# A change to a kernel

A Trainium2 kernel in Tile. Each change is traced through the code before it is run; then its result is given, and at the end why.

## The inputs

From the reference program:

~~~python
kernel_name = 'mk_conv_preact_d1_conv_nchw512_2eafdf'
def setup_inputs(seed: int = 0):
    np.random.seed(seed)
    _w = jnp.asarray
    def _rec_inputs():
        import jax
        import jax.numpy as jnp
        _gk = jax.random.key(seed)
        x = -0.0002928 + 1 * jax.random.normal(jax.random.fold_in(_gk, 1), (8, 512, 32, 32), jnp.float32)
        return x
    x = _rec_inputs()
    def _L0_conv_setup():
        import jax, jax.numpy as jnp
        import numpy as np
        B, C1, C2, N, F, HEADS, E = (8, 512, 512, 2, 32, 4, 0.5)
        C = int(C2 * E)
        HD = C // HEADS
        BN_EPS = 0.001
        def conv2d(x, w, pad):
            return jax.lax.conv_general_dilated(x, w, (1, 1), [(pad, pad), (pad, pad)], dimension_numbers=('NCHW', 'OIHW', 'NCHW'))
        def bn_eval(x, p):
            g, b, m, v = p
            s = (g / jnp.sqrt(v + BN_EPS))[:, None, None]
            return (x - m[:, None, None]) * s + b[:, None, None]
        def cbs(x, w, p, pad):
            return jax.nn.silu(bn_eval(conv2d(x, w, pad), p))
        def bot_attention(x, qkv_w, rw, rh):
            b, c, h, w = x.shape
            hw = h * w
            qkv = conv2d(x, qkv_w, 0).reshape(b, 3, HEADS, HD, hw)
            q, k, v = (qkv[:, 0], qkv[:, 1], qkv[:, 2])
            r = (rw + rh).reshape(1, HEADS, HD, hw)
            logits = jnp.einsum('bhdi,bhdj->bhij', q, k + r) * HD ** (-0.5)
            a = jax.nn.softmax(logits, axis=-1)
            out = jnp.einsum('bhij,bhdj->bhdi', a, v)
            return out.reshape(b, c, h, w)
        key = jax.random.key(seed)
        ks = iter(jax.random.split(key, 32))
        def nrm(shape, s=0.05):
            return jax.random.normal(next(ks), shape, jnp.float32) * s
        def bnp(cc):
            return jnp.stack([1.0 + 0.1 * jax.random.normal(next(ks), (cc,), jnp.float32), 0.1 * jax.random.normal(next(ks), (cc,), jnp.float32), 0.1 * jax.random.normal(next(ks), (cc,), jnp.float32), 0.5 + jax.random.uniform(next(ks), (cc,), jnp.float32)])
        return {'x': jax.random.normal(next(ks), (B, C1, F, F), jnp.float32), 'cv1_w': nrm((2 * C, C1, 1, 1)), 'cv1_bn': bnp(2 * C), 'cv2_w': nrm((C2, (2 + N) * C, 1, 1)), 'cv2_bn': bnp(C2), 'm_cv1_w': nrm((N, C, C, 3, 3)), 'm_cv1_bn': jnp.stack([bnp(C) for _ in range(N)]), 'm_qkv_w': nrm((N, 3 * C, C, 1, 1)), 'm_rw': jax.random.normal(next(ks), (N, 1, HEADS, HD, 1, F), jnp.float32), 'm_rh': jax.random.normal(next(ks), (N, 1, HEADS, HD, F, 1), jnp.float32), 'm_cv2_w': nrm((N, C, C, 1, 1)), 'm_cv2_bn': jnp.stack([bnp(C) for _ in range(N)])}
    _L0_conv_all = _L0_conv_setup()
    _L0_conv_in = {k: v for k, v in _L0_conv_all.items() if k in ('cv1_w', 'cv1_bn', 'cv2_w', 'cv2_bn', 'm_cv1_w', 'm_cv1_bn', 'm_qkv_w', 'm_rw', 'm_rh', 'm_cv2_w', 'm_cv2_bn', )}
    del _L0_conv_all
    return {
        "x": x,
        "L0_conv_cv1_w": _L0_conv_in["cv1_w"],
        "L0_conv_cv1_bn": _L0_conv_in["cv1_bn"],
        "L0_conv_cv2_w": _L0_conv_in["cv2_w"],
        "L0_conv_cv2_bn": _L0_conv_in["cv2_bn"],
        "L0_conv_m_cv1_w": _L0_conv_in["m_cv1_w"],
        "L0_conv_m_cv1_bn": _L0_conv_in["m_cv1_bn"],
        "L0_conv_m_qkv_w": _L0_conv_in["m_qkv_w"],
        "L0_conv_m_rw": _L0_conv_in["m_rw"],
        "L0_conv_m_rh": _L0_conv_in["m_rh"],
        "L0_conv_m_cv2_w": _L0_conv_in["m_cv2_w"],
        "L0_conv_m_cv2_bn": _L0_conv_in["m_cv2_bn"],
    }
~~~

## The kernel

This version passes the check below. Parts that the changes do not touch are left out, as marked.

~~~python
from contextlib import ExitStack
from types import SimpleNamespace
import concourse.bass as bass
import concourse.tile as tile
from concourse import mybir
from concourse._compat import with_exitstack
from concourse.bass import ts
from concourse.masks import make_identity
F32 = mybir.dt.float32
I32 = mybir.dt.int32
AF = mybir.ActivationFunctionType
ALU = mybir.AluOpType
AX = mybir.AxisListType
PSUM = bass.MemoryType.PSUM
PE = mybir.EngineType.PE
P = 128
BN_EPS = 1e-3
GN_EPS = 1e-5
GROUP = 16
HD = 64
SUM_MAX, SUM_MIN = 1e18, 1e-18
@with_exitstack
# ... lines 23 to 38 left out
):
    nc = tc.nc
    B, C1, HW = x.shape
    C2 = out.shape[1]
    N, C = m_cv1_w.shape[:2]
    F = m_rw.shape[2]
    NX = C1 // P
    NM = C // P
    NO = C2 // P
    NJ = HW // P
    HALF = 512
    NH = HW // HALF
    ROWS = HALF // F
    SCALE = HD**-0.5
    NPOS = 6
    NT = F // 4
    const = ctx.enter_context(tc.tile_pool(name="const", bufs=1))
    fast = ctx.enter_context(ExitStack())
    act = fast.enter_context(tc.tile_pool(name="act", bufs=1))
    def load_x(pool, b, c, bufs):
        xt = pool.tile([P, HW], F32, tag="x", name="x", bufs=bufs)
        src = x[b, ts(c, P), :] if isinstance(b, int) else x[bass.ds(b, 1), ts(c, P), :][0]
        nc.sync.dma_start(xt, src)
        return xt
    xs = [load_x(act, 0, c, NX) for c in range(NX)]
    def ring(shape, name):
        return const.tile(shape, F32, tag="u", name=name, bufs=4)
    def load_w1():
        w = ring([P, NX, 2 * C], "w1")
        nc.sync.dma_start(w, cv1_w.rearrange("(k p) o -> p k o", p=P))
        return w
    def load_w2():
        nk = (2 + N) * NM // 2
        ws = [ring([P, nk, C2], f"w2_{i}") for i in range(2)]
        for i, w in enumerate(ws):
            nc.sync.dma_start(w, cv2_w[ts(i, nk * P), :].rearrange("(k p) o -> p k o", p=P))
        return ws
    w1 = load_w1()
    bn_chunks = []
    def bn_slot(src, n):
        at = len(bn_chunks)
        for c in range(n):
            bn_chunks.append(src[ts(c, P), :])
        return at
    bn_cv1 = bn_slot(cv1_bn, NX)
    bn_m1 = [bn_slot(m_cv1_bn[n], NM) for n in range(N)]
    bn_m2 = [bn_slot(m_cv2_bn[n], NM) for n in range(N)]
    bn_cv2 = bn_slot(cv2_bn, NO)
    NBN = len(bn_chunks)
    bnp = const.tile([P, NBN, 4], F32, name="bnp")
    for i, src in enumerate(bn_chunks):
        nc.gpsimd.dma_start(bnp[:, i, :], src)
    qkv_sb = const.tile([P, N, NM, 3 * C], F32, name="qkv_sb")
    m2_sb = const.tile([P, N, NM, C], F32, name="m2_sb")
    rw_sb = const.tile([P, N, NM, F], F32, name="rw_sb")
    rh_sb = const.tile([P, N, NM, F], F32, name="rh_sb")
    def load_bottleneck(n):
        nc.sync.dma_start(qkv_sb[:, n], m_qkv_w[n].rearrange("(k p) o -> p k o", p=P))
        nc.sync.dma_start(rw_sb[:, n], m_rw[n].rearrange("(k p) f -> p k f", p=P))
        nc.sync.dma_start(rh_sb[:, n], m_rh[n].rearrange("(k p) f -> p k f", p=P))
        nc.sync.dma_start(m2_sb[:, n], m_cv2_w[n].rearrange("(k p) o -> p k o", p=P))
    ident = const.tile([P, P], F32, name="ident")
    make_identity(nc, ident)
    ones = const.tile([P, HD], F32, name="ones")
    nc.gpsimd.memset(ones, 1.0)
    gmat = const.tile([P, P // GROUP, GROUP], F32, name="gmat")
# ... lines 105 to 114 left out
    mhalf = const.tile([P, max(NBN, NX)], F32, name="mhalf")
    nc.gpsimd.memset(mhalf, -0.5)
    ypad = []
    for n in range(N + 1):
        yp = const.tile([P, NM, F + 2, F], F32, name=f"ypad{n}")
        for c in range(NM):
            nc.gpsimd.memset(yp[:, c, 0, :], 0.0)
            nc.gpsimd.memset(yp[:, c, F + 1, :], 0.0)
        ypad.append(yp)
    sh = const.tile([P, NBN], F32, name="sh")
    bh = const.tile([P, NBN], F32, name="bh")
    rstd = const.tile([P, NBN], F32, name="rstd")
    nc.vector.tensor_scalar(rstd, bnp[:, :, 3], BN_EPS, None, ALU.add)
    nc.gpsimd.tensor_tensor(rstd, rstd, mhalf[:, :NBN], ALU.pow)
    nc.vector.scalar_tensor_tensor(sh, bnp[:, :, 0], 0.5, rstd, ALU.mult, ALU.mult)
    nc.vector.tensor_tensor(bh, bnp[:, :, 2], sh, ALU.mult)
    nc.vector.scalar_tensor_tensor(bh, bnp[:, :, 1], 0.5, bh, ALU.mult, ALU.subtract)
    for at in bn_m1:
        nc.vector.tensor_scalar(sh[:, at : at + NM], sh[:, at : at + NM], 1 / 24, None, ALU.mult)
    u_dram = [
        [[tc.dram_tile([P, NPOS, 3, P], F32, name=f"u{n}{oc}{k}") for k in range(NM)] for oc in range(NM)]
        for n in range(N)
    ]
    def make_u(n, oc, k):
        raw = act.tile([P, 9, P], F32, tag="pt", name="raw", bufs=3)
        nc.sync.dma_start(raw, m_cv1_w[n, ts(k, P), :, ts(oc, P)])
        g0, g1, g2 = (raw[:, 3 * r : 3 * r + 3, :] for r in range(3))
        u = ring([P, NPOS, 3, P], "u_new")
        tmp = act.tile([P, 3, 3, P], F32, tag="wt", name="u_tmp", bufs=1)
        even, odd, wide = tmp[:, 0], tmp[:, 1], tmp[:, 2]
        nc.scalar.mul(u[:, 0], g0, 6.0)
        nc.scalar.mul(u[:, 5], g2, 24.0)
        nc.scalar.mul(odd, g1, -4.0)
        nc.vector.tensor_tensor(even, g0, g2, ALU.add)
        nc.vector.scalar_tensor_tensor(u[:, 1], even, -4.0, odd, ALU.mult, ALU.add)
        nc.vector.scalar_tensor_tensor(u[:, 2], even, -4.0, odd, ALU.mult, ALU.subtract)
        nc.vector.scalar_tensor_tensor(wide, g2, 4.0, g0, ALU.mult, ALU.add)
        nc.vector.scalar_tensor_tensor(u[:, 3], g1, 2.0, wide, ALU.mult, ALU.add)
        nc.vector.scalar_tensor_tensor(u[:, 4], g1, -2.0, wide, ALU.mult, ALU.add)
        nc.gpsimd.dma_start(u_dram[n][oc][k], u)
        return u
    def load_u(n, oc, k):
        u = ring([P, NPOS, 3, P], "u")
        nc.sync.dma_start(u, u_dram[n][oc][k])
        return u
    NSUM = B * N * NM * NH
    QP = 2 * HALF // P
    sums_all = const.tile([P, NSUM, QP], F32, name="sums_all")
    def img(ap):
        return ap.rearrange("p (h w) -> p h w", w=F)
    def inner(yp, c, half):
        return yp[:, c, 1 + half * ROWS : 1 + (half + 1) * ROWS, :].rearrange("p h w -> p (h w)")
    def stages(act, small, ps_big, ps_av, n_pt):
        def silu_parts(ps, k):
            h = act.tile([P, HALF], F32, tag="h", name="h", bufs=2)
            t = act.tile([P, HALF], F32, tag="t", name="t", bufs=2)
            nc.scalar.activation(h, ps, AF.Identity, scale=sh[:, k : k + 1], bias=bh[:, k : k + 1])
            nc.scalar.activation(t, h, AF.Tanh)
            return h, t
        def silu(dst, ps, k):
            h, t = silu_parts(ps, k)
            nc.vector.scalar_tensor_tensor(dst, t, 1.0, h, ALU.add, ALU.mult)
        def conv1x1(w_of, rhs_of, nk, ks=None, ps=None):
            if ps is None:
                ps = ps_big.tile([P, NH, HALF], F32, tag="big", name="ps")
            for k in range(nk) if ks is None else ks:
                for half in range(NH):
                    nc.tensor.matmul(
                        ps[:, half, :], w_of(k), rhs_of(k, half), start=(k == 0), stop=(k == nk - 1)
                    )
            return ps
        def rows_in(yp, k):
            v = act.tile([P, NPOS, NT, F + 2], F32, tag="pt", name="v_in", bufs=n_pt)
            nc.gpsimd.memset(v[:, :, :, 0:1], 0.0)
            nc.gpsimd.memset(v[:, :, :, F + 1 : F + 2], 0.0)
            tmp = act.tile([P, 3, NT, 2, F], F32, tag="wt", name="w_tmp", bufs=1)
            y = yp[:, k]
            def rows(a, n=1, step=1):
                return bass.AP(
                    tensor=y.tensor, offset=y[:, a : a + 1, :].offset,
                    ap=[y.ap[0], [4 * F, NT], [step * F, n], [1, F]],
                )
            def flat(ap):
                return ap.rearrange("p t a w -> p t (a w)")
            ba, ec, g = tmp[:, 0], tmp[:, 1], tmp[:, 2]
            nc.vector.scalar_tensor_tensor(
                flat(ba), flat(rows(1, 2)), -4.0, flat(rows(3, 2)), ALU.mult, ALU.add
            )
            nc.vector.tensor_tensor(flat(ec), flat(rows(3, 2)), flat(rows(1, 2)), ALU.subtract)
            nc.vector.tensor_tensor(g, rows(0, 2, 5), rows(2, 2), ALU.subtract)
            def to(pos):
                return v[:, pos, :, 1 : F + 1]
            stt, tt = nc.vector.scalar_tensor_tensor, nc.vector.tensor_tensor
            b_, a_, e_, c_, g0, g1 = ba[:, :, 0], ba[:, :, 1], ec[:, :, 0], ec[:, :, 1], g[:, :, 0], g[:, :, 1]
            tt(to(1), a_, b_, ALU.add)
            tt(to(2), a_, b_, ALU.subtract)
            stt(to(3), e_, 2.0, c_, ALU.mult, ALU.add)
            stt(to(4), e_, -2.0, c_, ALU.mult, ALU.add)
            stt(to(0), g0, 4.0, c_, ALU.mult, ALU.add)
            stt(to(5), e_, -4.0, g1, ALU.mult, ALU.add)
            return v
        def rows_out(dst, mid, end):
            m24 = act.tile([P, 2, NT * F], F32, tag="rs", name="m24", bufs=2)
            nc.scalar.copy(m24, mid[:, 1::2, :])
            sd = act.tile([P, 2, 2, NT * F], F32, tag="acc", name="sd", bufs=2)
            nc.vector.tensor_tensor(sd[:, :, 0], mid[:, 0::2, :], m24, ALU.add)
            nc.vector.tensor_tensor(sd[:, :, 1], mid[:, 0::2, :], m24, ALU.subtract)
            s_, d_, big_s, big_d = sd[:, 0, 0], sd[:, 0, 1], sd[:, 1, 0], sd[:, 1, 1]
            ends = act.tile([P, 2, NT * F], F32, tag="rs", name="ends", bufs=2)
            nc.vector.tensor_tensor(ends, end, sd[:, 0], ALU.add)
            def to(r):
                return dst.rearrange("p (t r w) -> p t r w", r=4, w=F)[:, :, r, :]
            def tiles(ap):
                return ap.rearrange("p (t w) -> p t w", w=F)
            stt = nc.vector.scalar_tensor_tensor
            nc.vector.tensor_tensor(to(0), tiles(ends[:, 0]), tiles(big_s), ALU.add)
            stt(to(1), tiles(big_d), 2.0, tiles(d_), ALU.mult, ALU.add)
            stt(to(2), tiles(big_s), 4.0, tiles(s_), ALU.mult, ALU.add)
            stt(to(3), tiles(big_d), 8.0, tiles(ends[:, 1]), ALU.mult, ALU.add)
        def gn_stats(mv, c, xt):
            st = small.tile([P, NH, 6], F32, tag="st", name="st")
            for half in range(NH):
                nc.vector.bn_stats(st[:, half, :], xt[:, ts(half, HALF)])
            nc.vector.bn_aggr(mv[:, c, :], st.rearrange("p a b -> p (a b)"))
        def gn_mean(mv):
            ps = ps_big.tile([P, NX], F32, tag="big", name="gm_ps")
            nc.tensor.matmul(ps, gmat, mv[:, :, 0], start=True, stop=True)
            gm = small.tile([P, NX], F32, tag="gm", name="gm")
            dev = small.tile([P, NX], F32, tag="dev", name="dev")
            nc.vector.tensor_copy(gm, ps)
            nc.vector.tensor_tensor(dev, mv[:, :, 0], gm, ALU.subtract)
            nc.vector.tensor_tensor(dev, dev, dev, ALU.mult)
            nc.vector.tensor_tensor(dev, dev, mv[:, :, 1], ALU.add)
            return gm, dev
        def gn_rstd(dev):
            ps = ps_big.tile([P, NX], F32, tag="big", name="gv_ps")
            nc.tensor.matmul(ps, gmat, dev, start=True, stop=True)
            gr = small.tile([P, NX], F32, tag="gr", name="gr")
            nc.vector.tensor_scalar(gr, ps, GN_EPS, None, ALU.add)
            nc.gpsimd.tensor_tensor(gr, gr, mhalf[:, :NX], ALU.pow)
            return gr
        def group_norm(xts):
            mv = small.tile([P, NX, 2], F32, tag="mv", name="mv", bufs=2)
            def stats(cs):
                for c in cs:
                    gn_stats(mv, c, xts[c])
            def apply(cs, gm, gr):
                for c in cs:
                    last = nc.vector.tensor_scalar(
                        xts[c], xts[c], gm[:, c : c + 1], gr[:, c : c + 1], ALU.subtract, ALU.mult
                    )
                return last
            stats(range(NX // 2))
            yield
            stats(range(NX // 2, NX))
            gm, dev = gn_mean(mv)
            yield
            gr = gn_rstd(dev)
            apply(range(NX // 2), gm, gr)
            yield
            yield apply(range(NX // 2, NX), gm, gr)
        def project(n, z):
            q = act.tile([P, NM, HW], F32, tag="q", name="q")
            kr = act.tile([P, NM, HW], F32, tag="k", name="kr")
            vT = act.tile([P, NJ, C], F32, tag="v", name="vT")
# ... lines 280 to 296 left out
            for j0 in range(0, NJ, per):
                ps = ps_big.tile([P, per, C], F32, tag="big", name="v_ps")
# ... lines 299 to 309 left out
        def attention_fast(n, z, at, behind):
            q, kr, vT = project(n, z)
            ao = act.tile([P, NM, HW], F32, tag="z", name="ao")
            groups = [(c, half) for c in range(NM) for half in range(NH)]
            steps = [(g, j) for g in range(len(groups)) for j in range(NJ)]
            PAIR = 2
            pairs = [steps[i : i + PAIR] for i in range(0, len(steps), PAIR)]
            pts, accs, avs = {}, {}, {}
            def logits(pair):
                g, j0 = pair[0]
                c, half = groups[g]
                pt = act.tile([P, PAIR, 2, HALF], F32, tag="pt", name="pt", bufs=n_pt)
                pts[pair[0]] = pt
                for i, (_, j) in enumerate(pair):
                    ps = ps_big.tile([P, 2, HALF], F32, tag="big", name="l_ps")
# ... lines 325 to 333 left out
                if j0 == 0:
                    accs[g] = act.tile([P, 2, HALF], F32, tag="acc", name="acc", bufs=2)
# ... lines 336 to 339 left out
            def times_v(pair):
# ... lines 341 to 343 left out
                if j0 == 0:
                    avs[g] = ps_av.tile([P, 2, HALF], F32, tag="av", name="av_ps")
# ... lines 346 to 359 left out
            def sums(g):
                ps = ps_big.tile([P, 2, HALF], F32, tag="big", name="s_ps")
# ... lines 362 to 370 left out
                rows = [act.tile([P, HALF], F32, tag=t, name="s_row", bufs=2) for t in ("h", "t")]
# ... lines 372 to 376 left out
            def total(g, s_dram):
                cs = small.tile([P, 2, QP], F32, tag="cs", name="cs", bufs=2)
                nc.sync.dma_start(cs, s_dram.rearrange("k h (i r) -> (h i) k r", r=QP))
                nc.vector.tensor_tensor(sums_all[:, at + g, :], cs[:, 0], cs[:, 1], ALU.add)
                return sums_all[:, at + g, :]
            def spread(g, s_dram):
                rs = act.tile([P, HALF], F32, tag="rs", name="rs", bufs=2)
                rc = small.tile([P, QP], F32, tag="rc", name="rc", bufs=2)
                nc.vector.reciprocal(rc, total(g, s_dram))
                r_dram = tc.dram_tile([2, HALF], F32, name=f"r_dram{at + g}")
                nc.sync.dma_start(r_dram.rearrange("h (i r) -> (h i) r", r=QP), rc)
                for hd in range(2):
                    nc.sync.dma_start(
                        rs[hd * HD : (hd + 1) * HD, :], r_dram[hd : hd + 1, :].to_broadcast([HD, HALF])
                    )
                return rs
            def scale(g, rs):
                c, half = groups[g]
                dst = ao[:, c, ts(half, HALF)]
                nc.vector.tensor_tensor(dst, dst, rs, ALU.mult)
            NQ = NJ // PAIR
# ... lines 398 to 422 left out
            rs = act.tile([P, HALF], F32, tag="rs", name="rs", bufs=2)
# ... lines 424 to 427 left out
        def attention_general(n, z):
            IB = 256
            NIB = HW // IB
            NIC = IB // P
            q, kr, vT = project(n, z)
            ao = act.tile([P, NM, HW], F32, tag="z", name="ao")
            for c in range(NM):
                for ib in range(NIB):
                    sums = small.tile([P, NIC, 2], F32, tag="sums", name="sums")
                    pts = [act.tile([P, NJ, IB], F32, tag="pt", name="gpt", bufs=n_pt) for _ in range(2)]
                    for ic in range(NIC):
                        i0 = ib * IB + ic * P
                        for hd in range(2):
                            r = slice(hd * HD, (hd + 1) * HD)
                            ps = ps_big.tile([P, NH, HALF], F32, tag="big", name="l_ps")
                            for half in range(NH):
                                nc.tensor.matmul(
                                    ps[:, half, :], q[r, c, i0 : i0 + P], kr[r, c, ts(half, HALF)],
                                    start=True, stop=True,
                                )
                            nm = small.tile([P, 1], F32, tag="nm", name="nm")
                            flat = ps.rearrange("p a b -> p (a b)")
                            nc.vector.tensor_reduce(nm, flat, AX.X, ALU.max, negate=True)
                            nc.vector.tensor_scalar(nm, nm, SCALE, None, ALU.mult)
                            e = act.tile([P, HW], F32, tag="e", name="e", bufs=1)
                            nc.scalar.activation(
                                e, flat, AF.Exp, bias=nm, scale=SCALE, accum_out=sums[:, ic, hd : hd + 1]
                            )
                            for g in range(0, NJ, 4):
                                tp = ps_av.tile([P, 4, P], F32, tag="av", name="tp")
                                for j in range(4):
                                    nc.tensor.transpose(tp[:, j, :], e[:, ts(g + j, P)], ident)
                                nc.vector.tensor_copy(pts[hd][:, g : g + 4, ts(ic, P)], tp)
                    ri = small.tile([P, NIC, 2], F32, tag="ri", name="ri")
                    nc.vector.reciprocal(ri, sums)
                    rb = small.tile([P, NIC, 2, HD], F32, tag="rb", name="rb", bufs=2)
                    nc.gpsimd.tensor_copy(rb, ri.unsqueeze(3).to_broadcast([P, NIC, 2, HD]))
                    ps = ps_av.tile([P, 2, IB], F32, tag="av", name="av_ps")
                    for ic in range(NIC):
                        nc.tensor.matmul(
                            ps[:, 1, ts(ic, P)], rb[:, ic].rearrange("p a b -> p (a b)"), ident,
                            start=True, stop=True,
                        )
                    for hd in range(2):
                        for j in range(NJ):
                            o = c * P + hd * HD
                            nc.tensor.matmul(
                                ps[hd * HD : (hd + 1) * HD, 0, :], vT[:, j, o : o + HD], pts[hd][:, j, :],
                                start=(j == 0), stop=(j == NJ - 1),
                            )
                    rs = small.tile([P, IB], F32, tag="rs", name="rs", bufs=2)
                    nc.scalar.copy(rs, ps[:, 1, :])
                    nc.vector.tensor_tensor(ao[:, c, ts(ib, IB)], ps[:, 0, :], rs, ALU.mult)
            return ao
        def cv1(w, xts, y0, y1, ocs):
            for oc in ocs:
                ps = conv1x1(lambda k: w[:, k, ts(oc, P)], lambda k, half: xts[k][:, ts(half, HALF)], NX)
                for half in range(NH):
                    dst = y0[:, oc, ts(half, HALF)] if oc < NM else inner(y1, oc - NM, half)
                    silu(dst, ps[:, half, :], bn_cv1 + oc)
        def conv3x3(n, vs, u_of):
            z = act.tile([P, NM, HW], F32, tag="z", name="z")
            for oc in range(NM):
                us = [u_of(oc, k) for k in range(NM)]
                mid = ps_big.tile([P, 4, NT * F], F32, tag="big", name="c3_mid")
                if oc % 2 == 0:
                    end = ps_av.tile([P, 2, NT * F], F32, tag="av", name="c3_end")
                else:
                    end = ps_big.tile([P, 2, NT * F], F32, tag="big", name="c3_end")
                for pos in (1, 2, 3, 4, 0, 5):
                    dst = mid[:, pos - 1, :] if 0 < pos < 5 else end[:, pos // 5, :]
                    for i in range(NM * 3):
                        k, dx = divmod(i, 3)
                        nc.tensor.matmul(
                            dst, us[k][:, pos, dx, :], vs[k][:, pos, :, dx : dx + F],
                            start=(i == 0), stop=(i == NM * 3 - 1),
                        )
                rows_out(z[:, oc, :], mid, end)
                k = bn_m1[n] + oc
                for half in range(NH):
                    part = z[:, oc, ts(half, HALF)]
                    t = act.tile([P, HALF], F32, tag="t", name="t", bufs=2)
                    nc.scalar.activation(t, part, AF.Tanh, scale=sh[:, k : k + 1], bias=bh[:, k : k + 1])
                    nc.vector.tensor_scalar(
                        part, part, sh[:, k : k + 1], bh[:, k : k + 1], ALU.mult, ALU.add
                    )
                    nc.vector.scalar_tensor_tensor(part, t, 1.0, part, ALU.add, ALU.mult)
            return z
        def m2(n, ao, yi, dst_of):
            pss = [ps_big.tile([P, NH, HALF], F32, tag="big", name="m2_ps") for _ in range(NM)]
            for half in range(NH):
                for oc in range(NM):
                    for k in range(NM):
                        nc.tensor.matmul(
                            pss[oc][:, half, :], m2_sb[:, n, k, ts(oc, P)], ao[:, k, ts(half, HALF)],
                            start=(k == 0), stop=(k == NM - 1),
                        )
            for half in range(NH):
                for oc in range(NM):
                    h, t = silu_parts(pss[oc][:, half, :], bn_m2[n] + oc)
                    nc.vector.scalar_tensor_tensor(t, t, 1.0, h, ALU.add, ALU.mult)
                    last = nc.vector.tensor_tensor(dst_of(oc, half), t, inner(yi, oc, half), ALU.add)
            return last
        def cv2_products(w2, ys, oc, ks, ps=None):
            def cat(k, half):
                part, c = divmod(k, NM)
                if part in (1, 2):
                    return inner(ys[part], c, half)
                return ys[part][:, c, ts(half, HALF)]
            nk = (2 + N) * NM
            return conv1x1(lambda k: w2[2 * k // nk][:, k % (nk // 2), ts(oc, P)], cat, nk, ks, ps)
        def cv2(b, w2, ys, begun=None):
            def rows_of(dram, oc, half):
                if isinstance(b, int):
                    return dram[b, ts(oc, P), ts(half, HALF)]
                return dram[bass.ds(b, 1), ts(oc, P), ts(half, HALF)][0]
            def residual(oc, half):
                t = act.tile([P, HALF], F32, tag="xr", name="x_res", bufs=2)
                nc.gpsimd.dma_start(t, rows_of(x, oc, half))
                return t
            pieces = [(oc, half) for oc in range(NO) for half in range(NH)]
            res = [residual(*pieces[0]), residual(*pieces[1])]
            for i, (oc, half) in enumerate(pieces):
                if half == 0:
                    ks = range((2 + N) * NM)
                    if i == 0 and begun is not None:
                        ps = cv2_products(w2, ys, oc, ks[-NM:], begun)
                    else:
                        ps = cv2_products(w2, ys, oc, ks)
                h, t = silu_parts(ps[:, half, :], bn_cv2 + oc)
                nc.vector.scalar_tensor_tensor(t, t, 1.0, h, ALU.add, ALU.mult)
                nc.vector.tensor_tensor(t, t, res.pop(0), ALU.add)
                q = nc.sync if isinstance(b, int) and i + 2 >= len(pieces) and b == B - 1 else nc.gpsimd
                q.dma_start(rows_of(out, oc, half), t)
                if i + 2 < len(pieces):
                    res.append(residual(*pieces[i + 2]))
        return SimpleNamespace(**locals())
    small = fast.enter_context(tc.tile_pool(name="small", bufs=4))
    ps_big = fast.enter_context(tc.tile_pool(name="ps_big", bufs=3, space=PSUM))
    ps_av = fast.enter_context(tc.tile_pool(name="ps_av", bufs=1, space=PSUM))
    s = stages(act, small, ps_big, ps_av, 3)
    def new_y0():
        return act.tile([P, NM, HW], F32, tag="y0", name="y0", bufs=2)
    Y0S, Y1S = range(NM), range(NM, 2 * NM)
    with tc.issue_after([*s.group_norm(xs)][-1].ins):
        us = {(0, 0): make_u(0, 0, 0), (0, 1): make_u(0, 0, 1), (1, 0): make_u(0, 1, 0)}
    y0 = new_y0()
    s.cv1(w1, xs, y0, ypad[0], [*Y1S, *Y0S])
    vs = [s.rows_in(ypad[0], k) for k in range(NM)]
    load_bottleneck(0)
    nxt = None
    for b in range(B):
        more = b + 1 < B
        get_u = make_u if b == 0 else load_u
        y1, y1n, y2 = ypad[b % 2], ypad[(b + 1) % 2], ypad[N]
        def u_of(n):
            def of(oc, k):
                return us.pop((oc, k)) if (oc, k) in us else get_u(n, oc, k)
            return of
        z = s.conv3x3(0, vs, u_of(0))
        if b == 0:
            load_bottleneck(1)
        if more:
            xs = [load_x(act, b + 1, c, NX) for c in range(NX)]
        norm = s.group_norm(xs) if more else iter(())
        wanted = [(0, 0), (0, 1), (1, 0)]
        def ahead():
            nonlocal w1
            if more and len(wanted) == 3:
                w1 = load_w1()
            next(norm, None)
            if wanted:
                at = wanted.pop(0)
                us[at] = get_u(1, *at)
        def first():
            nonlocal nxt
            if more:
                nxt = new_y0()
                s.cv1(w1, xs, nxt, y1n, Y1S[: NM // 2])
        def second():
            if more:
                s.cv1(w1, xs, nxt, y1n, Y1S[NM // 2 :])
        NG = NM * NH
        ao, check = s.attention_fast(0, z, b * N * NM * NH, {**{g: ahead for g in range(NG)}, NG: first, NG + 1: second})
        last = s.m2(0, ao, y1, lambda oc, half: inner(y2, oc, half))
        if more:
            s.cv1(w1, xs, nxt, y1n, Y0S)
        vs = [s.rows_in(y2, k) for k in range(NM)]
        with tc.issue_after(last.ins):
            check()
        z = s.conv3x3(1, vs, u_of(1))
        w2 = begun = None
        def ahead():
            nonlocal w2
            w2 = load_w2()
            if more:
                for k in range(NM):
                    us[0, k] = load_u(0, 0, k)
        def first():
            nonlocal begun
            begun = s.cv2_products(w2, (y0, y1, y2), 0, range(N * NM))
        def second():
            s.cv2_products(w2, (y0, y1, y2), 0, range(N * NM, (1 + N) * NM), begun)
        ao, check = s.attention_fast(1, z, (b * N + 1) * NM * NH, {1: ahead, NG: first, NG + 1: second})
        ylast = act.tile([P, NM, HW], F32, tag="v", name="ylast")
        last = s.m2(1, ao, y2, lambda oc, half: ylast[:, oc, ts(half, HALF)])
        with tc.issue_after(last.ins):
            check()
            if more:
                vs = [s.rows_in(y1n, k) for k in range(NM)]
        s.cv2(b, w2, (y0, y1, y2, ylast), begun)
        y0 = nxt
    ends = const.tile([P, 2], F32, name="ends")
    flat_sums = sums_all.rearrange("p a b -> p (a b)")
    nc.vector.tensor_reduce(ends[:, 0:1], flat_sums, AX.X, ALU.max)
    nc.vector.tensor_reduce(ends[:, 1:2], flat_sums, AX.X, ALU.min)
    good = const.tile([P, 1], F32, name="good")
    nc.vector.tensor_scalar(ends[:, 0:1], ends[:, 0:1], SUM_MAX, None, ALU.is_lt)
    nc.vector.tensor_scalar(ends[:, 1:2], ends[:, 1:2], SUM_MIN, None, ALU.is_gt)
    nc.vector.tensor_tensor(good, ends[:, 0:1], ends[:, 1:2], ALU.mult)
    g_ps = ps_av.tile([1, 1], F32, tag="av", name="g_ps")
    nc.tensor.matmul(g_ps, good, ones[:, 0:1], start=True, stop=True)
    n_good = const.tile([1, 1], I32, name="n_good")
    nc.vector.tensor_copy(n_good, g_ps)
    fast.close()
    held = nc.values_load(n_good[0:1, 0:1])
    with tc.If(held < P):
        with ExitStack() as gs:
            g_act = gs.enter_context(tc.tile_pool(name="g_act", bufs=1))
            g_small = gs.enter_context(tc.tile_pool(name="g_small", bufs=4))
            g_big = gs.enter_context(tc.tile_pool(name="g_big", bufs=2, space=PSUM))
            g_av = gs.enter_context(tc.tile_pool(name="g_av", bufs=2, space=PSUM))
            g = stages(g_act, g_small, g_big, g_av, 2)
            with tc.For_i(0, B, 1) as b:
                xts = [load_x(g_act, b, c, NX) for c in range(NX)]
                for _ in g.group_norm(xts):
                    pass
                g_y0 = g_act.tile([P, NM, HW], F32, tag="y0", name="y0")
                g.cv1(load_w1(), xts, g_y0, ypad[0], range(2 * NM))
                yi = ypad[0]
                for n in range(N):
                    vs = [g.rows_in(yi, k) for k in range(NM)]
                    ao = g.attention_general(n, g.conv3x3(n, vs, lambda oc, k: load_u(n, oc, k)))
                    if n + 1 < N:
                        g.m2(n, ao, yi, lambda oc, half: inner(ypad[N], oc, half))
                        yi = ypad[N]
                g_last = g_act.tile([P, NM, HW], F32, tag="v", name="ylast")
                g.m2(N - 1, ao, yi, lambda oc, half: g_last[:, oc, ts(half, HALF)])
                g.cv2(b, load_w2(), (g_y0, ypad[0], ypad[N], g_last))
_ORDER = [
    "x", "cv1_w", "cv1_bn", "cv2_w", "cv2_bn", "m_cv1_w", "m_cv1_bn", "m_qkv_w", "m_rw", "m_rh",
# ... lines 679 to 683 left out
    b, c1, f, _ = a["x"].shape
# ... lines 685 to 698 left out
def kernel(**inputs):
    import concourse.bacc as bacc
    from concourse.bass_utils import run_bass_kernel_spmd
    shape = tuple(inputs["x"].shape)
# ... lines 703 to 705 left out
    for name in _ORDER:
        a = laid[name]
        arrays[f"in_{name}_dram"] = a
        args.append(
            nc.dram_tensor(f"in_{name}_dram", a.shape, mybir.dt.from_np(a.dtype), kind="ExternalInput").ap()
        )
    flat = (shape[0], shape[1], shape[2] * shape[3])
    args.append(nc.dram_tensor("out_0_dram", flat, F32, kind="ExternalOutput").ap())
# ... lines 714 to 718 left out
~~~

## The check

Each version is built for the chip and then run in the instruction-level simulator with its race detector on. The run must end, and the outputs must be finite and agree with the reference within bounds. A version can fail by a data race, a semaphore race, a deadlock, NaN or inf, wrong values, a read of memory that it has not written, or a refusal by the build. The simulator fills memory that was never written with NaN and refuses most reads of bytes that still belong to an earlier tile. Tile gives a tile its slot at its first write; tiles of one tag take their slots in the order in which the code first writes them, while other ready work may be reordered; a deadlock over slots is found when the kernel is built. The race detector takes semaphore waits and drains, with what follows from them, as order. Queue order serves between TensorE's matmuls and transposes, except in the row-tile case below; on another engine it does not order a compute instruction's write after an earlier compute instruction's read, whatever the distance. It also counts as data races, when nothing orders them, two engines on one PSUM bank and 32-partition quadrant, reads included; two matmuls from different row tiles of one tiling mode into one bank and quadrant; and two Pool instructions in which different Q7 cores both read or both write the same 16 partitions, the cores being counted from each operand's start partition. A wait on an engine's compute instruction covers its earlier compute instructions. Most reads of SBUF or PSUM bytes last written under another tensor's name are refused, padding included.

## Change 1, to the kernel above

~~~diff
--- before.py
+++ after.py
@@ -50,8 +50,9 @@
     NH = HW // HALF
     ROWS = HALF // F
     SCALE = HD**-0.5
-    NPOS = 6
-    NT = F // 4
+    NT, NW = F // 4, F // 2
+    PAIRS = 3
+    NC = 4
     const = ctx.enter_context(tc.tile_pool(name="const", bufs=1))
     fast = ctx.enter_context(ExitStack())
     act = fast.enter_context(tc.tile_pool(name="act", bufs=1))
@@ -62,7 +63,7 @@
         return xt
     xs = [load_x(act, 0, c, NX) for c in range(NX)]
     def ring(shape, name):
-        return const.tile(shape, F32, tag="u", name=name, bufs=4)
+        return const.tile(shape, F32, tag="u", name=name, bufs=5)
     def load_w1():
         w = ring([P, NX, 2 * C], "w1")
         nc.sync.dma_start(w, cv1_w.rearrange("(k p) o -> p k o", p=P))
@@ -130,32 +131,44 @@
     nc.vector.tensor_tensor(bh, bnp[:, :, 2], sh, ALU.mult)
     nc.vector.scalar_tensor_tensor(bh, bnp[:, :, 1], 0.5, bh, ALU.mult, ALU.subtract)
     for at in bn_m1:
-        nc.vector.tensor_scalar(sh[:, at : at + NM], sh[:, at : at + NM], 1 / 24, None, ALU.mult)
+        nc.vector.tensor_scalar(sh[:, at : at + NM], sh[:, at : at + NM], 1 / 48, None, ALU.mult)
     u_dram = [
-        [[tc.dram_tile([P, NPOS, 3, P], F32, name=f"u{n}{oc}{k}") for k in range(NM)] for oc in range(NM)]
+        [[tc.dram_tile([P, NM, 2, NC, P], F32, name=f"u{n}{oc}{i}") for i in range(PAIRS)] for oc in range(NM)]
         for n in range(N)
     ]
-    def make_u(n, oc, k):
+    def new_u(name):
+        return ring([P, NM, 2, NC, P], name)
+    def make_u(n, oc, k, us):
         raw = act.tile([P, 9, P], F32, tag="pt", name="raw", bufs=3)
         nc.sync.dma_start(raw, m_cv1_w[n, ts(k, P), :, ts(oc, P)])
         g0, g1, g2 = (raw[:, 3 * r : 3 * r + 3, :] for r in range(3))
-        u = ring([P, NPOS, 3, P], "u_new")
-        tmp = act.tile([P, 3, 3, P], F32, tag="wt", name="u_tmp", bufs=1)
+        rows = act.tile([P, 6, 3, P], F32, tag="z", name="u_rows", bufs=1)
+        tmp = act.tile([P, 3, 3, P], F32, tag="k", name="u_tmp", bufs=1)
         even, odd, wide = tmp[:, 0], tmp[:, 1], tmp[:, 2]
-        nc.scalar.mul(u[:, 0], g0, 6.0)
-        nc.scalar.mul(u[:, 5], g2, 24.0)
+        stt, tt = nc.vector.scalar_tensor_tensor, nc.vector.tensor_tensor
+        nc.scalar.mul(rows[:, 4], g0, 6.0)
+        nc.scalar.mul(rows[:, 5], g2, 24.0)
         nc.scalar.mul(odd, g1, -4.0)
-        nc.vector.tensor_tensor(even, g0, g2, ALU.add)
-        nc.vector.scalar_tensor_tensor(u[:, 1], even, -4.0, odd, ALU.mult, ALU.add)
-        nc.vector.scalar_tensor_tensor(u[:, 2], even, -4.0, odd, ALU.mult, ALU.subtract)
-        nc.vector.scalar_tensor_tensor(wide, g2, 4.0, g0, ALU.mult, ALU.add)
-        nc.vector.scalar_tensor_tensor(u[:, 3], g1, 2.0, wide, ALU.mult, ALU.add)
-        nc.vector.scalar_tensor_tensor(u[:, 4], g1, -2.0, wide, ALU.mult, ALU.add)
-        nc.gpsimd.dma_start(u_dram[n][oc][k], u)
-        return u
-    def load_u(n, oc, k):
-        u = ring([P, NPOS, 3, P], "u")
-        nc.sync.dma_start(u, u_dram[n][oc][k])
+        tt(even, g0, g2, ALU.add)
+        stt(rows[:, 0], even, -4.0, odd, ALU.mult, ALU.add)
+        stt(rows[:, 1], even, -4.0, odd, ALU.mult, ALU.subtract)
+        stt(wide, g2, 4.0, g0, ALU.mult, ALU.add)
+        stt(rows[:, 2], g1, 2.0, wide, ALU.mult, ALU.add)
+        stt(rows[:, 3], g1, -2.0, wide, ALU.mult, ALU.add)
+        for i in range(PAIRS):
+            c0, c1, c2 = (rows[:, 2 * i : 2 * i + 2, c, :] for c in range(3))
+            u = us[i][:, k]
+            both = tmp[:, i, 0:2, :]
+            tt(both, c0, c2, ALU.add)
+            tt(u[:, :, 1, :], both, c1, ALU.add)
+            tt(u[:, :, 2, :], both, c1, ALU.subtract)
+            nc.scalar.mul(u[:, :, 0, :], c0, 2.0)
+            nc.scalar.mul(u[:, :, 3, :], c2, 2.0)
+            if k == NM - 1:
+                nc.gpsimd.dma_start(u_dram[n][oc][i], us[i])
+    def load_u(n, oc, i):
+        u = new_u("u")
+        nc.sync.dma_start(u, u_dram[n][oc][i])
         return u
     NSUM = B * N * NM * NH
     QP = 2 * HALF // P
@@ -183,54 +196,77 @@
                         ps[:, half, :], w_of(k), rhs_of(k, half), start=(k == 0), stop=(k == nk - 1)
                     )
             return ps
-        def rows_in(yp, k):
-            v = act.tile([P, NPOS, NT, F + 2], F32, tag="pt", name="v_in", bufs=n_pt)
-            nc.gpsimd.memset(v[:, :, :, 0:1], 0.0)
-            nc.gpsimd.memset(v[:, :, :, F + 1 : F + 2], 0.0)
-            tmp = act.tile([P, 3, NT, 2, F], F32, tag="wt", name="w_tmp", bufs=1)
-            y = yp[:, k]
-            def rows(a, n=1, step=1):
-                return bass.AP(
-                    tensor=y.tensor, offset=y[:, a : a + 1, :].offset,
-                    ap=[y.ap[0], [4 * F, NT], [step * F, n], [1, F]],
-                )
-            def flat(ap):
-                return ap.rearrange("p t a w -> p t (a w)")
-            ba, ec, g = tmp[:, 0], tmp[:, 1], tmp[:, 2]
-            nc.vector.scalar_tensor_tensor(
-                flat(ba), flat(rows(1, 2)), -4.0, flat(rows(3, 2)), ALU.mult, ALU.add
-            )
-            nc.vector.tensor_tensor(flat(ec), flat(rows(3, 2)), flat(rows(1, 2)), ALU.subtract)
-            nc.vector.tensor_tensor(g, rows(0, 2, 5), rows(2, 2), ALU.subtract)
-            def to(pos):
-                return v[:, pos, :, 1 : F + 1]
+        def tiles_in(yp):
             stt, tt = nc.vector.scalar_tensor_tensor, nc.vector.tensor_tensor
-            b_, a_, e_, c_, g0, g1 = ba[:, :, 0], ba[:, :, 1], ec[:, :, 0], ec[:, :, 1], g[:, :, 0], g[:, :, 1]
-            tt(to(1), a_, b_, ALU.add)
-            tt(to(2), a_, b_, ALU.subtract)
-            stt(to(3), e_, 2.0, c_, ALU.mult, ALU.add)
-            stt(to(4), e_, -2.0, c_, ALU.mult, ALU.add)
-            stt(to(0), g0, 4.0, c_, ALU.mult, ALU.add)
-            stt(to(5), e_, -4.0, g1, ALU.mult, ALU.add)
-            return v
-        def rows_out(dst, mid, end):
-            m24 = act.tile([P, 2, NT * F], F32, tag="rs", name="m24", bufs=2)
-            nc.scalar.copy(m24, mid[:, 1::2, :])
+            vs, ecs = [], []
+            for i in range(PAIRS):
+                v_all = act.tile([P, NM, 2, NC, NT * NW], F32, tag="pt", name="v_in", bufs=n_pt)
+                for k in range(NM):
+                    y = yp[:, k]
+                    def rows(a, n=1, step=1):
+                        return bass.AP(
+                            tensor=y.tensor, offset=y[:, a : a + 1, :].offset,
+                            ap=[y.ap[0], [4 * F, NT], [step * F, n], [1, F]],
+                        )
+                    def flat(ap):
+                        return ap.rearrange("p t a w -> p t (a w)")
+                    def tmp(tag):
+                        return act.tile([P, NT, 2, F], F32, tag=tag, name="w_tmp", bufs=2)
+                    e = act.tile([P, 2, NT, F + 2], F32, tag="acc", name="w_rows", bufs=2)
+                    nc.gpsimd.memset(e[:, :, :, 0:1], 0.0)
+                    nc.gpsimd.memset(e[:, :, :, F + 1 : F + 2], 0.0)
+                    to = [e[:, r, :, 1 : F + 1] for r in range(2)]
+                    if i == 0:
+                        ba = tmp("rs")
+                        stt(flat(ba), flat(rows(1, 2)), -4.0, flat(rows(3, 2)), ALU.mult, ALU.add)
+                        tt(to[0], ba[:, :, 1], ba[:, :, 0], ALU.add)
+                        tt(to[1], ba[:, :, 1], ba[:, :, 0], ALU.subtract)
+                    elif i == 1:
+                        ec = tmp("wt")
+                        ecs.append(ec)
+                        tt(flat(ec), flat(rows(3, 2)), flat(rows(1, 2)), ALU.subtract)
+                        stt(to[0], ec[:, :, 0], 2.0, ec[:, :, 1], ALU.mult, ALU.add)
+                        stt(to[1], ec[:, :, 0], -2.0, ec[:, :, 1], ALU.mult, ALU.add)
+                    else:
+                        ec, g = ecs[k], tmp("rs")
+                        tt(g, rows(0, 2, 5), rows(2, 2), ALU.subtract)
+                        stt(to[0], g[:, :, 0], 4.0, ec[:, :, 1], ALU.mult, ALU.add)
+                        stt(to[1], ec[:, :, 0], -4.0, g[:, :, 1], ALU.mult, ALU.add)
+                    v = v_all[:, k].rearrange("p r c (t j) -> p r t j c", j=NW)
+                    def pairs_of(a):
+                        return e[:, :, :, a : a + F].rearrange("p r t (j b) -> p r t j b", b=2)
+                    mid = pairs_of(1)
+                    tt(v[..., 1], mid[..., 0], mid[..., 1], ALU.add)
+                    tt(v[..., 2], mid[..., 1], mid[..., 0], ALU.subtract)
+                    tt(v[..., 0::3], pairs_of(0), pairs_of(2), ALU.subtract)
+                vs.append(v_all)
+            return vs
+        def columns_out(r, ps):
+            m2 = act.tile([P, 2, NT * NW], F32, tag="h", name="m2", bufs=2)
+            nc.scalar.copy(m2, ps[:, :, 2, :])
+            nc.vector.tensor_tensor(r[..., 0], ps[:, :, 1, :], m2, ALU.add)
+            nc.vector.tensor_tensor(r[..., 1], ps[:, :, 1, :], m2, ALU.subtract)
+            nc.vector.tensor_tensor(r[..., 0], ps[:, :, 0, :], r[..., 0], ALU.add)
+            nc.vector.scalar_tensor_tensor(r[..., 1], ps[:, :, 3, :], -1.0, r[..., 1], ALU.mult, ALU.add)
+        def rows_out(dst, r12, r34, ends):
             sd = act.tile([P, 2, 2, NT * F], F32, tag="acc", name="sd", bufs=2)
-            nc.vector.tensor_tensor(sd[:, :, 0], mid[:, 0::2, :], m24, ALU.add)
-            nc.vector.tensor_tensor(sd[:, :, 1], mid[:, 0::2, :], m24, ALU.subtract)
             s_, d_, big_s, big_d = sd[:, 0, 0], sd[:, 0, 1], sd[:, 1, 0], sd[:, 1, 1]
-            ends = act.tile([P, 2, NT * F], F32, tag="rs", name="ends", bufs=2)
-            nc.vector.tensor_tensor(ends, end, sd[:, 0], ALU.add)
-            def to(r):
-                return dst.rearrange("p (t r w) -> p t r w", r=4, w=F)[:, :, r, :]
+            stt, tt = nc.vector.scalar_tensor_tensor, nc.vector.tensor_tensor
             def tiles(ap):
                 return ap.rearrange("p (t w) -> p t w", w=F)
-            stt = nc.vector.scalar_tensor_tensor
-            nc.vector.tensor_tensor(to(0), tiles(ends[:, 0]), tiles(big_s), ALU.add)
-            stt(to(1), tiles(big_d), 2.0, tiles(d_), ALU.mult, ALU.add)
-            stt(to(2), tiles(big_s), 4.0, tiles(s_), ALU.mult, ALU.add)
-            stt(to(3), tiles(big_d), 8.0, tiles(ends[:, 1]), ALU.mult, ALU.add)
+            def to(r):
+                return dst.rearrange("p (t r w) -> p r t w", r=4, w=F)[:, r]
+            def first():
+                for i, rr in enumerate((r12, r34)):
+                    tt(sd[:, i, 0], rr[:, 0], rr[:, 1], ALU.add)
+                    tt(sd[:, i, 1], rr[:, 0], rr[:, 1], ALU.subtract)
+                stt(to(1), tiles(big_d), 2.0, tiles(d_), ALU.mult, ALU.add)
+                stt(to(2), tiles(big_s), 4.0, tiles(s_), ALU.mult, ALU.add)
+            def last():
+                tt(ends, ends, sd[:, 0], ALU.add)
+                tt(to(0), tiles(ends[:, 0]), tiles(big_s), ALU.add)
+                stt(to(3), tiles(big_d), 8.0, tiles(ends[:, 1]), ALU.mult, ALU.add)
+            return first, last
         def gn_stats(mv, c, xt):
             st = small.tile([P, NH, 6], F32, tag="st", name="st")
             for half in range(NH):
@@ -488,30 +524,28 @@
         def conv3x3(n, vs, u_of):
             z = act.tile([P, NM, HW], F32, tag="z", name="z")
             for oc in range(NM):
-                us = [u_of(oc, k) for k in range(NM)]
-                mid = ps_big.tile([P, 4, NT * F], F32, tag="big", name="c3_mid")
-                if oc % 2 == 0:
-                    end = ps_av.tile([P, 2, NT * F], F32, tag="av", name="c3_end")
-                else:
-                    end = ps_big.tile([P, 2, NT * F], F32, tag="big", name="c3_end")
-                for pos in (1, 2, 3, 4, 0, 5):
-                    dst = mid[:, pos - 1, :] if 0 < pos < 5 else end[:, pos // 5, :]
-                    for i in range(NM * 3):
-                        k, dx = divmod(i, 3)
-                        nc.tensor.matmul(
-                            dst, us[k][:, pos, dx, :], vs[k][:, pos, :, dx : dx + F],
-                            start=(i == 0), stop=(i == NM * 3 - 1),
-                        )
-                rows_out(z[:, oc, :], mid, end)
-                k = bn_m1[n] + oc
+                us = u_of(oc)
+                r = act.tile([P, 2, 2, NT * NW, 2], F32, tag="acc", name="r_mid", bufs=2)
+                ends = act.tile([P, 2, NT * NW, 2], F32, tag="rs", name="r_ends", bufs=2)
+                rs = (r[:, 0], r[:, 1], ends)
+                flat = [a.rearrange("p r q o -> p r (q o)") for a in rs]
+                first, last = rows_out(z[:, oc, :], *flat)
+                for i in range(PAIRS):
+                    ps = ps_big.tile([P, 2, NC, NT * NW], F32, tag="big", name="c3_ps")
+                    for row in range(2):
+                        for col in range(NC):
+                            for k in range(NM):
+                                nc.tensor.matmul(
+                                    ps[:, row, col, :], us[i][:, k, row, col, :], vs[i][:, k, row, col, :],
+                                    start=(k == 0), stop=(k == NM - 1),
+                                )
+                    columns_out(rs[i], ps)
+                    if i == 1:
+                        first()
+                last()
                 for half in range(NH):
                     part = z[:, oc, ts(half, HALF)]
-                    t = act.tile([P, HALF], F32, tag="t", name="t", bufs=2)
-                    nc.scalar.activation(t, part, AF.Tanh, scale=sh[:, k : k + 1], bias=bh[:, k : k + 1])
-                    nc.vector.tensor_scalar(
-                        part, part, sh[:, k : k + 1], bh[:, k : k + 1], ALU.mult, ALU.add
-                    )
-                    nc.vector.scalar_tensor_tensor(part, t, 1.0, part, ALU.add, ALU.mult)
+                    silu(part, part, bn_m1[n] + oc)
             return z
         def m2(n, ao, yi, dst_of):
             pss = [ps_big.tile([P, NH, HALF], F32, tag="big", name="m2_ps") for _ in range(NM)]
@@ -569,20 +603,27 @@
     def new_y0():
         return act.tile([P, NM, HW], F32, tag="y0", name="y0", bufs=2)
     Y0S, Y1S = range(NM), range(NM, 2 * NM)
+    us = {}
+    def make_all(n, oc):
+        for i in range(PAIRS):
+            us[oc, i] = new_u("u_new")
+        for k in range(NM):
+            make_u(n, oc, k, [us[oc, i] for i in range(PAIRS)])
     with tc.issue_after([*s.group_norm(xs)][-1].ins):
-        us = {(0, 0): make_u(0, 0, 0), (0, 1): make_u(0, 0, 1), (1, 0): make_u(0, 1, 0)}
+        make_all(0, 0)
     y0 = new_y0()
     s.cv1(w1, xs, y0, ypad[0], [*Y1S, *Y0S])
-    vs = [s.rows_in(ypad[0], k) for k in range(NM)]
+    vs = s.tiles_in(ypad[0])
     load_bottleneck(0)
     nxt = None
     for b in range(B):
         more = b + 1 < B
-        get_u = make_u if b == 0 else load_u
         y1, y1n, y2 = ypad[b % 2], ypad[(b + 1) % 2], ypad[N]
         def u_of(n):
-            def of(oc, k):
-                return us.pop((oc, k)) if (oc, k) in us else get_u(n, oc, k)
+            def of(oc):
+                if b == 0 and (oc, 0) not in us:
+                    make_all(n, oc)
+                return [us.pop((oc, i)) if (oc, i) in us else load_u(n, oc, i) for i in range(PAIRS)]
             return of
         z = s.conv3x3(0, vs, u_of(0))
         if b == 0:
@@ -590,15 +631,21 @@
         if more:
             xs = [load_x(act, b + 1, c, NX) for c in range(NX)]
         norm = s.group_norm(xs) if more else iter(())
-        wanted = [(0, 0), (0, 1), (1, 0)]
+        groups = iter(range(NM * NH))
         def ahead():
             nonlocal w1
-            if more and len(wanted) == 3:
-                w1 = load_w1()
+            g = next(groups)
             next(norm, None)
-            if wanted:
-                at = wanted.pop(0)
-                us[at] = get_u(1, *at)
+            if g == 0:
+                if more:
+                    w1 = load_w1()
+                for at in ((0, 0), (0, 1), (0, 2), (1, 0)):
+                    if b > 0:
+                        us[at] = load_u(1, *at)
+                    elif at[0] == 0:
+                        us[at] = new_u("u_new")
+            if b == 0 and g < NM:
+                make_u(1, 0, g, [us[0, i] for i in range(PAIRS)])
         def first():
             nonlocal nxt
             if more:
@@ -612,7 +659,7 @@
         last = s.m2(0, ao, y1, lambda oc, half: inner(y2, oc, half))
         if more:
             s.cv1(w1, xs, nxt, y1n, Y0S)
-        vs = [s.rows_in(y2, k) for k in range(NM)]
+        vs = s.tiles_in(y2)
         with tc.issue_after(last.ins):
             check()
         z = s.conv3x3(1, vs, u_of(1))
@@ -621,8 +668,8 @@
             nonlocal w2
             w2 = load_w2()
             if more:
-                for k in range(NM):
-                    us[0, k] = load_u(0, 0, k)
+                for i in range(PAIRS):
+                    us[0, i] = load_u(0, 0, i)
         def first():
             nonlocal begun
             begun = s.cv2_products(w2, (y0, y1, y2), 0, range(N * NM))
@@ -634,7 +681,7 @@
         with tc.issue_after(last.ins):
             check()
             if more:
-                vs = [s.rows_in(y1n, k) for k in range(NM)]
+                vs = s.tiles_in(y1n)
         s.cv2(b, w2, (y0, y1, y2, ylast), begun)
         y0 = nxt
     ends = const.tile([P, 2], F32, name="ends")
@@ -657,7 +704,7 @@
             g_small = gs.enter_context(tc.tile_pool(name="g_small", bufs=4))
             g_big = gs.enter_context(tc.tile_pool(name="g_big", bufs=2, space=PSUM))
             g_av = gs.enter_context(tc.tile_pool(name="g_av", bufs=2, space=PSUM))
-            g = stages(g_act, g_small, g_big, g_av, 2)
+            g = stages(g_act, g_small, g_big, g_av, 3)
             with tc.For_i(0, B, 1) as b:
                 xts = [load_x(g_act, b, c, NX) for c in range(NX)]
                 for _ in g.group_norm(xts):
@@ -666,8 +713,8 @@
                 g.cv1(load_w1(), xts, g_y0, ypad[0], range(2 * NM))
                 yi = ypad[0]
                 for n in range(N):
-                    vs = [g.rows_in(yi, k) for k in range(NM)]
-                    ao = g.attention_general(n, g.conv3x3(n, vs, lambda oc, k: load_u(n, oc, k)))
+                    z = g.conv3x3(n, g.tiles_in(yi), lambda oc: [load_u(n, oc, i) for i in range(PAIRS)])
+                    ao = g.attention_general(n, z)
                     if n + 1 < N:
                         g.m2(n, ao, yi, lambda oc, half: inner(ypad[N], oc, half))
                         yi = ypad[N]
~~~

### Trace

1. Hunks in order, what each touches.
 - Constants: `NPOS` goes, `NW = F // 2` = 16, `PAIRS = 3`, `NC = 4`; NT = 8, NM = 2.
 - `ring`: tag "u" goes from 4 to 5 slots.
 - BN fold: 1/24 becomes 1/48.
 - `u_dram`, `new_u`, `make_u`, `load_u`: a u tile is now `[P, NM, 2, NC, P]` per pair; `raw` stays on tag "pt" (3 slots), `u_rows` goes on tag "z", `u_tmp` on tag "k".
 - `rows_in` becomes `tiles_in`: three `v_in` tiles on "pt", temporaries on "rs", "wt", "acc".
 - `columns_out`, `rows_out`: tags "h", "acc".
 - `conv3x3`: `r_mid` on "acc", `r_ends` on "rs", `c3_ps` on "big"; `silu` replaces the hand-written tail.
 - Main: `make_all`, `us`, `u_of`, `ahead`, the preloads.
 - General path: `n_pt` 3, new calls of the conv.

2. Arithmetic of the columns. With d_c = e[2j+c], `mid = pairs_of(1)` gives d1 and d2, so v1 = d1+d2 and v2 = d2-d1. `pairs_of(0)` minus `pairs_of(2)` gives d0-d2 in c=0 and d1-d3 in c=3. The weights are 2g0, g0+g1+g2, g0-g1+g2, 2g2, twice the usual ones. `columns_out` forms m0+m1+m2 and m1-m2-m3. The factor 2 on top of 24 is taken out by `1 / 48`, and `bh` is computed before that fold. Values agree.

3. Row order. `rows[:, 0..3]` are the old positions 1 to 4, `rows[:, 4]` is 6·g0 (old 0) and `rows[:, 5]` is 24·g2 (old 5). `tiles_in` builds pair 0 as a+b, a-b; pair 1 as ±2e+c; pair 2 as 4g0+c, g1-4e. That is the same order. `rows_out` makes `sd[:, 0]` = (s, d), and `tt(ends, ends, sd[:, 0], ALU.add)` adds s to position 0 and d to position 5, as before. `silu(part, part, ...)` gives (tanh h + 1)·h with h the same affine.

4. PSUM. `c3_ps` is 2·4·128·4 = 4096 bytes, two banks; each `row` fills one 2 KiB bank. Four groups per bank run one after another (k=0 start, k=1 stop). By the Trainium skill's page on PSUM, a start clears the bank's written-bits but not its data, so a closed group keeps its sums. Harmless.

5. SBUF space in bytes per partition.
 - const: u 5·8192 = 40960; bnp 256; qkv 12288; m2 4096; rw and rh 1024; ident 512; ones 256; gmat 512; mhalf 64; ypad 3·8704 = 26112; sh, bh, rstd 192; sums_all 2048; the three small ones 96. Sum 88416.
 - act: x 16384; pt 24576; wt 2·2048 = 4096; z max(8192, 9216) = 9216; h and t 8192; rs 4096; acc 8192; q, k, v 24576; y0 16384; xr 4096. Sum 119808.
 - small: about 900.
 - Total about 209124. The skill's SBUF page gives about 208 KiB usable, 212992. Some 3.8 KiB are left, if the unprinted lines hold no further tag. The growth is 4096 - 2048 + 1024 = 3072. The printed lines fit.

6. Operand shapes. `tt(v[..., 0::3], pairs_of(0), pairs_of(2), ...)` has four free dimensions as written: [512,2], [16,8], [1,16], [384,2] for the output. t and j merge to [1,128], leaving three; in the inputs r and t merge (272 = 8·34) and j and b merge, leaving two. Passing code already has a `tensor_tensor` with three free dimensions that do not merge, `rows(0, 2, 5)`. The pattern can therefore be expressed in three; whether the builder merges by itself is not printed. Open, small weight.

7. Ring "u" at the start of b=0. w1 takes the first slot and `make_all(0, 0)` three more. `make_all(0, 1)` then needs the fifth slot, w1's slot (free after cv1) and the slot of pair 0 of oc=0 (free after its matmuls and its store). All of those come earlier in the code than the new writes. No cycle in this tag.

8. Tag "pt" at the same place. Does `raw` find a slot in `make_all(0, 1)`? Slots: `bufs=3` for raw, `n_pt` = 3 for `v_in`.
 - `make_all(0, 0)` writes raw twice; both are read by `make_u` and become free.
 - `vs = s.tiles_in(ypad[0])` writes `v_in` for i = 0, 1, 2: all three slots are taken.
 - `conv3x3(0, vs, ...)`, oc=0: `us` holds (0,0..2), they are popped, and the matmuls read vs[0], vs[1], vs[2].
 - oc=1: `if b == 0 and (oc, 0) not in us` is true, because nothing put (1, 0) there. `make_all(0, 1)` calls `make_u(0, 1, 0, ...)`, which begins `nc.sync.dma_start(raw, ...)`. That is the first write of a fourth "pt" tile.

9. Who frees a "pt" slot? Each `v_in` is also read by oc=1's matmuls, `vs[i][:, k, row, col, :]`, so vs[0] is released only after pair 0 of oc=1. Those matmuls take `us[0][:, k, row, col, :]` as the other operand, written by `make_u` from `rows`, which come from `raw`. So raw waits for vs[0], vs[0] for the oc=1 matmuls, and those for raw. The cycle holds in every order, because the v tiles come first in tag order and no reordering frees one. The old code held only two `v_in` tiles in these three slots, so its `raw` had the third.

10. A second cycle, on tag "z". `u_rows` uses "z" with one slot. In `conv3x3`, oc=0's `first()` writes `z[:, 0, :]`, and then `make_all(0, 1)` wants `u_rows` on that slot. z is released only after its readers in `project`, whose input also needs z's oc=1 half, made with weights derived from `u_rows`. The printed lines show z as `project`'s input and project's body is partly left out; oc=1's own writes to z already hold the slot, and they need those weights. This closes a cycle independently of step 9.

11. Remaining places. At b=0, n=1 the preload in `ahead` makes only oc=0, so `make_all(1, 1)` repeats the same shape. For b > 0, `load_u` needs no "pt" or "z" tile. In the general path the convolution only loads u.

12. Weighing. The arithmetic, PSUM and printed space hold. Step 6's operand form is only a possible fault. The slot cycles of steps 9 and 10 depend on no timing and are met when the build schedules b=0's first convolution at oc=1. The forecast is a deadlock over slots, found by the build.

Verdict before the run: it deadlocks (chance of passing: 3 in 100).

### Result

The version deadlocked.

~~~text
DeadlockException: Deadlock detected!
Tile x_res_2372 (needed by I-2373, InstDMACopy from kernel.py::580) is waiting for a slot of tag 'xr' of pool 'act' (bufs=2); all of that tag's slots are held by x_res_2357, x_res_2359.
Tile raw_489 (needed by I-490, InstDMACopy from kernel.py::143) is waiting for a slot of tag 'pt' of pool 'act' (bufs=3); all of that tag's slots are held by v_in_327, v_in_348, v_in_369.
Tile x_2673 (needed by I-2674, InstDMACopy from kernel.py::62) is waiting for a slot of tag 'x' (without tag= or offset=, a tile's tag is its name) of pool 'act' (bufs=4); all of that tag's slots are held by x_643, x_645, x_647, x_649.
If the tiles on a line above must be live at the same time, raise bufs= for their tag or give some of them another tag.
  line 761, in kernel: with tile.TileContext(nc) as tc:
~~~

## Trying a fix

Step 9 found it: `raw_489` waits on "pt", whose 3 slots `v_in_327`, `v_in_348`, `v_in_369` hold. Steps 10 and 11 add "z" and n=1. A repair must finish all weight transforms before `tiles_in`; the five-slot ring requires reloading the others from `u_dram`.

~~~diff
--- before.py
+++ after.py
@@ -611,5 +611,8 @@
             make_u(n, oc, k, [us[oc, i] for i in range(PAIRS)])
     with tc.issue_after([*s.group_norm(xs)][-1].ins):
-        make_all(0, 0)
+        for n in reversed(range(N)):
+            for oc in reversed(range(NM)):
+                us.clear()
+                make_all(n, oc)
     y0 = new_y0()
     s.cv1(w1, xs, y0, ypad[0], [*Y1S, *Y0S])
@@ -622,6 +625,4 @@
         def u_of(n):
             def of(oc):
-                if b == 0 and (oc, 0) not in us:
-                    make_all(n, oc)
                 return [us.pop((oc, i)) if (oc, i) in us else load_u(n, oc, i) for i in range(PAIRS)]
             return of
@@ -641,10 +642,5 @@
                     w1 = load_w1()
                 for at in ((0, 0), (0, 1), (0, 2), (1, 0)):
-                    if b > 0:
-                        us[at] = load_u(1, *at)
-                    elif at[0] == 0:
-                        us[at] = new_u("u_new")
-            if b == 0 and g < NM:
-                make_u(1, 0, g, [us[0, i] for i in range(PAIRS)])
+                    us[at] = load_u(1, *at)
         def first():
             nonlocal nxt
~~~

No `raw`, `u_rows` or `u_tmp` is written after the first `tiles_in`, so none can wait on `v_in`, `z` or `kr`. Stored u tiles free their ring slots; only three stay for oc=0. The preload needs w1 plus four, exactly five. SBUF use is unchanged. What remains is a hidden second fault, likely around the new "rs" and "acc" tiles near `check()`, whose lines are left out, or in the operand form of step 6. Chance of passing: 80 in 100.

The patched version passed the check.

The run confirms that no slot cycle is left; the patched version was not run on a chip. The patch cures the fault and keeps the two-dimensional transform. It gives up making weights during b=0's convolutions and attention, and three sets are reloaded. The tiles keep their tags "pt", "z" and "k"; only their writes come earlier, and the three tags were not tested apart. "A repair must finish" is too strong: giving these tiles tags that are free while the convolution and the attention run would break the same waits. The forecast's second fault did not appear.

## Why change 1 failed

The stated check gives the first half of the rule: a tile gets its slot at its first write, in code order within a tag; the other half is that a slot is freed only after the last access, read or write, to the tile in it. Here the last readers also need what the waiting tile feeds. The message's other two lines follow from this: the slots of `xr` and `x` that they name are freed only by work that comes after the blocked convolution.

The original kernel also put `raw` on `pt`, but `rows_in` held two tiles there, which left the third slot. Its temporaries were on `wt`, away from `z` and `k`.

On a chip. The build stops while the instructions are being ordered, so no program exists and nothing reaches a chip.

The trace in hindsight. The forecast was right. Step 9 decided it, with step 8's three `v_in` in three slots.

Step 8's "fourth "pt" tile" is the fourth wanted at once; two raws and three `v_in` precede it, so it is the sixth written.

Step 10's second cycle on `z` follows from printed lines: oc=1's own writes to z suffice. No run shows it apart: the message does not name `u_rows`, and the patched version keeps `u_rows` on `z` but writes it before the first convolution.

Step 11 passes over `ahead` at b=0: its `make_u` puts `u_tmp` on `k`, the one slot that `kr` holds through the attention's logits. The patched version removes that call too.

Step 6's doubt is settled: the patched version keeps that operand and passes. Step 5's byte totals recount correctly.

To carry over. When a change makes more tiles of a shared tag live at once, count them against `bufs` at every later first write of that tag, and ask whether the readers that would free a slot depend on the tile that waits for it.
